# Rescheduling of the expert-routing chain, its position matmuls and the row scatters across the attention steps

A Trainium2 kernel in raw Bass, reviewed for correctness before it was run.

## The reference

~~~python
import numpy as np
import jax
import jax.numpy as jnp
def _softmax(x, axis=-1):
    return jax.nn.softmax(x, axis=axis)
def _gelu(x):
    return jax.nn.gelu(x, approximate=True)
def _silu(x):
    return jax.nn.silu(x)
def _sigmoid(x):
    return jax.nn.sigmoid(x)
def _layernorm(x, axis=-1, eps=1e-05):
    m = jnp.mean(x, axis=axis, keepdims=True)
    v = jnp.var(x, axis=axis, keepdims=True)
    return (x - m) / jnp.sqrt(v + eps)
def _scatter_add(tgt, idx, src, axis=0):
    return tgt.at[idx].add(src)
def _segment_sum(src, seg, n):
    return jax.ops.segment_sum(src, seg, n)
kernel_name = 'mk_xattn_ffn_d1_seqx_r8_f3c8b1'
def setup_inputs(seed: int=0):
    np.random.seed(seed)
    _w = jnp.asarray
    def _rec_inputs():
        import jax
        import jax.numpy as jnp
        _rk = jax.random.key(seed)
        x = -0.0002928 + 1 * jax.random.normal(jax.random.fold_in(_rk, 1), (64, 64, 256), jnp.float32)
        _lenS = 64 - jax.random.randint(jax.random.fold_in(_rk, 7), (64,), 0, max(1, 64 // 4) + 1, jnp.int32)
        _lenS2 = 64 - jax.random.randint(jax.random.fold_in(_rk, 8), (64,), 0, max(1, 64 // 4) + 1, jnp.int32)
        _ctx_2048P = jax.random.normal(jax.random.fold_in(_rk, 11), (64, 16, 256), jnp.float32)
        _ctx_2048c = jax.random.dirichlet(jax.random.fold_in(_rk, 511), 0.3 * jnp.ones((16,), jnp.float32), (64, 64))
        _ctx_2048t = jnp.einsum('bsk,bkd->bsd', _ctx_2048c, _ctx_2048P)
        _ctx_2048t = _ctx_2048t * jax.lax.rsqrt(jnp.mean(jnp.square(_ctx_2048t)) + 1e-12) * 0.953939
        ctx_2048 = -1.39393e-06 + 0.999914 * (_ctx_2048t + 0.3 * jax.random.normal(jax.random.fold_in(_rk, 611), (64, 64, 256), jnp.float32))
        return (x, ctx_2048)
    x, ctx_2048 = _rec_inputs()
    def _L0_xattn_setup():
        import math
        import jax, jax.numpy as jnp
        import numpy as np
        N_HEADS = 8
        CHANNELS = 64
        K_CH = CHANNELS // N_HEADS
        THETA = 10000.0
        def _rope_freqs(length, dim):
            inv_freq = 1.0 / THETA ** (jnp.arange(0, dim, 2, dtype=jnp.float32) / dim)
            f = jnp.arange(length, dtype=jnp.float32)[:, None] * inv_freq[None, :]
            return jnp.concatenate([f, f], axis=-1)
        def _apply_rotary(pos, t):
            half = t.shape[-1] // 2
            rot = jnp.concatenate([-t[..., half:], t[..., :half]], axis=-1)
            return t * jnp.cos(pos) + rot * jnp.sin(pos)
        def _proj(inp, W, b):
            return jnp.einsum('oc,bct->bot', W, inp) + b[None, :, None]
        key = jax.random.key(seed)
        ks = jax.random.split(key, 10)
        B, C, T = (4, CHANNELS, 256)
        bound = math.sqrt(6.0 / (C + C))
        def w(k):
            return jax.random.uniform(k, (C, C), jnp.float32, -bound, bound)
        return {'x': jax.random.normal(ks[0], (B, C, T), jnp.float32), 'c': jax.random.normal(ks[1], (B, C, T), jnp.float32), 'Wq': w(ks[2]), 'bq': jnp.zeros((C,), jnp.float32), 'Wk': w(ks[3]), 'bk': jnp.zeros((C,), jnp.float32), 'Wv': w(ks[4]), 'bv': jnp.zeros((C,), jnp.float32), 'Wo': w(ks[5]), 'bo': jnp.zeros((C,), jnp.float32)}
    _L0_xattn_all = _L0_xattn_setup()
    _L0_xattn_in = {k: v for k, v in _L0_xattn_all.items() if k in ('Wq', 'bq', 'Wk', 'bk', 'Wv', 'bv', 'Wo', 'bo')}
    del _L0_xattn_all
    def _L0_ffn_setup():
        import jax, jax.numpy as jnp
        import numpy as np
        TOPK = 2
        NORM_TOPK = True
        SCALE = 1.0
        EPS = 1e-09
        key = jax.random.key(seed)
        ks = jax.random.split(key, 9)
        h, i, E = (256, 128, 16)
        std = 0.02
        return {'x': jax.random.normal(ks[0], (1, 256, h), jnp.float32), 'Wr': jax.random.normal(ks[1], (E, h), jnp.float32) * std, 'bias': jnp.zeros((E,), jnp.float32), 'Wg': jax.random.normal(ks[2], (E, h, i), jnp.float32) * std, 'Wu': jax.random.normal(ks[3], (E, h, i), jnp.float32) * std, 'Wd': jax.random.normal(ks[4], (E, i, h), jnp.float32) * std, 'sWg': jax.random.normal(ks[5], (h, i), jnp.float32) * std, 'sWu': jax.random.normal(ks[6], (h, i), jnp.float32) * std, 'sWd': jax.random.normal(ks[7], (i, h), jnp.float32) * std}
    _L0_ffn_all = _L0_ffn_setup()
    _L0_ffn_in = {k: v for k, v in _L0_ffn_all.items() if k in ('Wr', 'bias', 'Wg', 'Wu', 'Wd', 'sWg', 'sWu', 'sWd')}
    del _L0_ffn_all
    return {'x': x, 'ctx_2048': ctx_2048, 'L0_xattn_Wq': _L0_xattn_in['Wq'], 'L0_xattn_bq': _L0_xattn_in['bq'], 'L0_xattn_Wk': _L0_xattn_in['Wk'], 'L0_xattn_bk': _L0_xattn_in['bk'], 'L0_xattn_Wv': _L0_xattn_in['Wv'], 'L0_xattn_bv': _L0_xattn_in['bv'], 'L0_xattn_Wo': _L0_xattn_in['Wo'], 'L0_xattn_bo': _L0_xattn_in['bo'], 'L0_ffn_Wr': _L0_ffn_in['Wr'], 'L0_ffn_bias': _L0_ffn_in['bias'], 'L0_ffn_Wg': _L0_ffn_in['Wg'], 'L0_ffn_Wu': _L0_ffn_in['Wu'], 'L0_ffn_Wd': _L0_ffn_in['Wd'], 'L0_ffn_sWg': _L0_ffn_in['sWg'], 'L0_ffn_sWu': _L0_ffn_in['sWu'], 'L0_ffn_sWd': _L0_ffn_in['sWd']}
def reference(x, ctx_2048, L0_xattn_Wq, L0_xattn_bq, L0_xattn_Wk, L0_xattn_bk, L0_xattn_Wv, L0_xattn_bv, L0_xattn_Wo, L0_xattn_bo, L0_ffn_Wr, L0_ffn_bias, L0_ffn_Wg, L0_ffn_Wu, L0_ffn_Wd, L0_ffn_sWg, L0_ffn_sWu, L0_ffn_sWd):
    import jax
    import jax.numpy as jnp
    def _L0_xattn_ref(x, c, Wq, bq, Wk, bk, Wv, bv, Wo, bo):
        import math
        import jax, jax.numpy as jnp
        import numpy as np
        N_HEADS = 8
        CHANNELS = 64
        K_CH = CHANNELS // N_HEADS
        THETA = 10000.0
        def _rope_freqs(length, dim):
            inv_freq = 1.0 / THETA ** (jnp.arange(0, dim, 2, dtype=jnp.float32) / dim)
            f = jnp.arange(length, dtype=jnp.float32)[:, None] * inv_freq[None, :]
            return jnp.concatenate([f, f], axis=-1)
        def _apply_rotary(pos, t):
            half = t.shape[-1] // 2
            rot = jnp.concatenate([-t[..., half:], t[..., :half]], axis=-1)
            return t * jnp.cos(pos) + rot * jnp.sin(pos)
        def _proj(inp, W, b):
            return jnp.einsum('oc,bct->bot', W, inp) + b[None, :, None]
        b, _, t_t = x.shape
        t_s = c.shape[2]
        q_emb = _rope_freqs(t_t, K_CH)
        k_emb = _rope_freqs(t_s, K_CH)
        def split_heads(t):
            return t.reshape(b, N_HEADS, K_CH, t.shape[2]).transpose(0, 1, 3, 2)
        q = split_heads(_proj(x, Wq, bq))
        k = split_heads(_proj(c, Wk, bk))
        v = split_heads(_proj(c, Wv, bv))
        q = _apply_rotary(q_emb, q)
        k = _apply_rotary(k_emb, k)
        scores = jnp.einsum('bhtc,bhsc->bhts', q, k) / math.sqrt(K_CH)
        p_attn = jax.nn.softmax(scores, axis=-1)
        out = jnp.einsum('bhts,bhsc->bhtc', p_attn, v)
        out = out.transpose(0, 1, 3, 2).reshape(b, N_HEADS * K_CH, t_t)
        return _proj(out, Wo, bo)
    def _L0_ffn_ref(x, Wr, bias, Wg, Wu, Wd, sWg, sWu, sWd):
        import jax, jax.numpy as jnp
        import numpy as np
        TOPK = 2
        NORM_TOPK = True
        SCALE = 1.0
        EPS = 1e-09
        b, s, h = x.shape
        E = Wr.shape[0]
        xt = x.reshape(b * s, h)
        logits = xt @ Wr.T + bias
        probs = jax.nn.softmax(logits, axis=-1)
        topk_val, topk_idx = jax.lax.top_k(probs, TOPK)
        if NORM_TOPK:
            w = topk_val / (jnp.sum(topk_val, axis=-1, keepdims=True) + EPS)
        else:
            w = topk_val
        w = w * SCALE
        g = jnp.einsum('th,ehi->tei', xt, Wg)
        u = jnp.einsum('th,ehi->tei', xt, Wu)
        y = jnp.einsum('tei,eih->teh', jax.nn.silu(g) * u, Wd)
        oh = jax.nn.one_hot(topk_idx, E, dtype=x.dtype)
        routed = jnp.einsum('tke,tk,teh->th', oh, w, y)
        shared = jax.nn.silu(xt @ sWg) * (xt @ sWu) @ sWd
        return (routed + shared).reshape(b, s, h)
    x = x + _L0_xattn_ref(_layernorm(x, axis=-1), ctx_2048, L0_xattn_Wq, L0_xattn_bq, L0_xattn_Wk, L0_xattn_bk, L0_xattn_Wv, L0_xattn_bv, L0_xattn_Wo, L0_xattn_bo)
    x = x + _L0_ffn_ref(_layernorm(x, axis=-1), L0_ffn_Wr, L0_ffn_bias, L0_ffn_Wg, L0_ffn_Wu, L0_ffn_Wd, L0_ffn_sWg, L0_ffn_sWu, L0_ffn_sWd)
    return x
_drawn_inputs = setup_inputs
def setup_inputs(seed=0):
    import zlib
    import numpy as np
    out = dict(_drawn_inputs(seed))
    spreads = {'L0_xattn_bq': (0.0, 0.1),
     'L0_xattn_bk': (0.0, 0.676),
     'L0_xattn_bv': (0.0, 0.389),
     'L0_xattn_bo': (0.0, 0.333),
     'L0_ffn_bias': (0.0, 0.8)}
    factors = {'L0_ffn_Wr': 7.57,
     'L0_ffn_Wg': 7.009,
     'L0_ffn_Wu': 6.93,
     'L0_ffn_Wd': 6.93,
     'L0_ffn_sWg': 5.048,
     'L0_ffn_sWu': 4.928,
     'L0_ffn_sWd': 4.959}
    for name, (base, spread) in spreads.items():
        noise = np.random.default_rng([zlib.crc32(name.encode()), seed]).standard_normal(out[name].shape)
        drawn = base * np.exp(spread * noise) if base else spread * noise
        out[name] = jnp.asarray(drawn.astype(out[name].dtype))
    for name, factor in factors.items():
        out[name] = (out[name] * factor).astype(out[name].dtype)
    return out
~~~

## The kernel before

This version passed the check below.

Parts that the change does not touch are left out, as marked.

~~~python
import itertools
from contextlib import ExitStack
import concourse.bass as bass
from concourse import mybir
ALU = mybir.AluOpType
ACT = mybir.ActivationFunctionType
AX = mybir.AxisListType
F32 = mybir.dt.float32
BF16 = mybir.dt.bfloat16
I32 = mybir.dt.int32
class Step:
    def __init__(self, r, i=None, turn=4):
        self.r, self.i, self.turn = r, i, turn
    def batch(self, off=0):
        return self.r + off if self.i is None else self.turn * self.i + (self.r + off)
    def pair(self, off=0):
        h = (self.r + off) // 2
        return h if self.i is None else self.turn // 2 * self.i + h
    def mod(self, n, off=0):
        return (self.r + off) % n
    def odd_pair(self, off=0):
        return (self.r + off) // 2 % 2
    def value(self, per_batch, add):
        v = per_batch * self.r + add
        return v if self.i is None else (self.turn * per_batch) * self.i + v
    def pairs(self, off, per=1, add=0):
        v = per * ((self.r + off) // 2) + add
        return v if self.i is None else (self.turn // 2 * per) * self.i + v
    def turns(self, off, n, per, add=0):
        v = per * ((self.r + off) // n) + add
        return v if self.i is None else (self.turn // n * per) * self.i + v
    def has(self, off, n=64):
        return self.i is not None or 0 <= self.r + off < n
def wait(eng, sem, value, most=None):
    if isinstance(value, int):
        if most is not None:
            value = min(value, most)
        if value <= 0:
            return
    eng.wait_ge(sem, value)
def xattn_moe(nc, x, ctx_in, w6, bias6, rope, ident_in, w_router, b_router, w_gu, w_down,
              shared_gu, shared_down, counts, below, out):
    NB, C, T = 64, 64, 256
    P = 128
    H, D = 8, 8
    ORDER = (0, 2, 4, 6, 1, 3, 5, 7)
    NP = NB // 2
    PARTS = 3
    KR = PARTS * PARTS * D
    MROW = 96
    SCALE = float(D) ** -0.5
    EPS = 1e-5
    E, I = 16, 128
    TT = NP
    NS = 80
    ROW = T + 4
    BIG = 1024.0
    REGION = 4224
    BLANK = E * REGION
    RING = 12
    GROUP = 4
    SIZES = (4,) * 7 + (2, 2)
    GROUPS = len(SIZES)
    W = GROUP * E
    def first_of(g):
        return sum(SIZES[:g])
    def ranked(g, ops):
        return 1 + sum(16 + n for n in SIZES[:g]) + ops
    def placed(g, k):
        return ranked(g, 12 + SIZES[g] + 2 * k + 2)
    EARLY = 18
    SPOTS = ((64, 3), (64, 5), (64, 7), (65, 3), (65, 6), (66, 3), (68, 1), (68, 4), (68, 6), (69, 1), (69, 4),
             (69, 6), (70, 0), (70, 2), (70, 4), (70, 6), (71, 0), (71, 2), (71, 4), (71, 6), (72, 0))
    LATE_COPY = 28
    slots = nc.dram_tensor("slots", (BLANK + P, ROW), F32, kind="Internal").ap()
    results = nc.dram_tensor("results", (2 * TT * P, T), F32, kind="Internal").ap()
    SLOTS = PARTS + 2 * PARTS - 1
    scratch = nc.dram_tensor("parts", (NB, SLOTS, C, T), BF16, kind="Internal").ap()
    with ExitStack() as stack:
        def sb(name, shape, dt=F32):
            return stack.enter_context(nc.sbuf_tensor(name, shape, dt))
        def psum(name):
            return stack.enter_context(nc.psum_tensor(name, [P, 512], F32))
        def sem(name):
            return stack.enter_context(nc.semaphore(name))
        X = sb("X", [P, NP, T])
        ctx_kv = sb("ctx_kv", [P, 4, T])
# ... lines 88 to 105 left out
        QK = sb("QK", [P, 8, H, T], BF16)
        Q = [QK[:, i] for i in range(4)]
        K = [QK[:, 4 + i] for i in range(4)]
        M = sb("M", [P, 2, 2 * H])
# ... lines 110 to 112 left out
        V = [wide[:, 1024 * i:1024 * i + 1024].rearrange("p (s b h e) -> p s b h e", s=2, b=2, h=H) for i in range(2)]
        Pr = [sb(f"Pr{i}", [P, 2 * T]) for i in range(H)]
        Vcols = [wide[:, 1024 * i:1024 * i + 1024] for i in range(2)]
        O = sb("O", [P, T])
        rden = sb("rden", [P, 16])
        On = [sb(f"On{i}", [P, 2, P]) for i in range(2)]
        OT = sb("OT", [P, T])
# ... lines 120 to 122 left out
        newton = sb("newton", [P, 3])
        ring = sb("ring", [P, RING, ROW])
        xT_all = sb("xT_all", [P, TT, 2, P])
        xTs = [xn[:, i].rearrange("p (c n) -> p c n", c=2) for i in range(2)]
# ... lines 127 to 136 left out
        LG = sb("LG", [P, TT * E])
        route_sb = sb("route_sb", [P, 8, W])
        GE, PA, PB, OH0, OH1, MM = [route_sb[:, i] for i in range(6)]
        CU = [route_sb[:, 6 + i] for i in range(2)]
        ix = sb("ix", [P, 2, GROUP])[:]
        m1 = sb("m1", [P, 2, TT])[:]
        slot = sb("slot", [P, 2, TT], I32)
        small = sb("small", [P, 12, E])
        base, total, n_f, end, le, per, ones = [small[:, i] for i in range(7)]
        n_i, fill_at = small[:, 7].bitcast(I32), small[:, 8].bitcast(I32)
        tab_f = sb("tab_f", [P, 4])
# ... lines 148 to 170 left out
        S_BANK = (taken[:H], taken[H:])
        S_BACK = [[next(d for d in range(1, 9) if taken[H * m + k - d] == taken[H * m + k]) for k in range(H)]
# ... lines 173 to 267 left out
        FIRST, LAST = -8, 73
        DRAIN = 64
        LOOP = None
# ... lines 271 to 283 left out
        PAD = 64
        MINUS = -1.0058441162109375
        Qf, Kf = [q.bitcast(F32) for q in Q], [k.bitcast(F32) for k in K]
        def shared_tile(at, k):
            return SPOTS.index((at.r, k)) if (at.r, k) in SPOTS else -1
        def fill_rows(half, engine):
            _, rows = nc.values_load_multi_w_load_instructions(
                fill_at[0:1, E // 2 * half:E // 2 * (half + 1)], engines=[engine], min_val=0, max_val=BLANK - P,
# ... lines 292 to 297 left out
        def _(sp):
# ... lines 299 to 308 left out
            def alone(sem_, value):
                wait(sp, sem_, known(value))
            def known(index):
                if not isinstance(index, int):
                    sp.compute_val(index)
                return index
            def load(dst, sems, at, off, pair):
                p = at.odd_pair(off)
                sp.dma_start(dst[:, p:p + 1, :].rearrange("p a t -> p (a t)"),
# ... lines 318 to 342 left out
            def step(at):
# ... lines 344 to 382 left out
                if at.has(5):
                    pair = known(at.pair(5))
                    alone(s_pt, at.value(1, 6))
                    n, qk_ = at.mod(4, 5), at.mod(2, 5)
                    dst = scratch.rearrange("(n b) s c t -> n b c s t", b=2)
                    for half in range(2):
                        to = dst[bass.ds(pair, 1), half:half + 1].rearrange("n b c s t -> (n b c) s t")
                        own = parts[C * half:C * half + C, at.odd_pair(5), qk_]
                        sp.dma_start(to[:, PARTS * qk_:PARTS * qk_ + PARTS], own).then_inc(s_ptw[n], 16)
                        if qk_:
# ... lines 393 to 397 left out
            def feed(at):
                if at.has(0, NS):
                    read = known(at.value(1, -7))
                    row = early[at.r] if at.i is None and at.r < 8 else nc.values_load(first_row[0:1, bass.ds(at.batch(), 1)], engines=[mybir.EngineType.SP],
                                         min_val=0, max_val=BLANK,
                                         skip_runtime_bounds_check_because="at most the blank tile's row by its minimum")
# ... lines 404 to 411 left out
            sp.wait_ge(s_fill, 16 * (E + 1))
            sp.wait_ge(s_PV, 2 * NB)
            steps(sp, feed, 0, (8, 72), NS, 8)
            for i in range(8):
# ... lines 416 to 434 left out
        def _(pool):
# ... lines 436 to 438 left out
            for n, (piece, fill) in enumerate(pieces):
                wait(pool, s_zero, n)
                nc.gpsimd.memset(piece, fill).then_inc(s_zero, 1)
            pool.wait_ge(s_zero, len(pieces))
            nc.gpsimd.memset(blank, 0.0).then_inc(s_blank, 1)
            pool.wait_ge(s_blank, 1)
            nc.gpsimd.iota(blank[:, T:T + 1].bitcast(mybir.dt.int32), pattern=[[0, 1]], base=2 * TT * P,
                           channel_multiplier=1).then_inc(s_blank, 1)
            pool.wait_ge(s_blank, 2)
            nc.gpsimd.memset(ring[:, :, T + 1:ROW], 0.0).then_inc(s_id, 1)
            nc.gpsimd.iota(tile_no[:, 0:1].bitcast(I32), pattern=[[0, 1]], base=0,
                           channel_multiplier=1).then_inc(s_const, 1)
            numbered = [1]
            def number(g, k):
                first = GROUP * g % RING
                if GROUP * g < LATE_COPY:
                    wait(pool, (s_second, s_first)[k], 16 * GROUP * (g - 2 if k == 0 else g + 1))
                else:
                    first = (first + GROUP * k) % RING
                    wait(pool, s_second, 16 * GROUP * (g - 2 + k))
                nc.gpsimd.iota(ring[:, first:first + GROUP, T:T + 1].bitcast(I32), pattern=[[1, GROUP], [0, 1]],
                               base=TT * P * k + GROUP * P * g, channel_multiplier=GROUP).then_inc(s_id, 1)
                numbered[0] += 1
                pool.wait_ge(s_id, numbered[0])
            def scatter(g, k, first, end):
                pool.wait_ge(s_rt, placed(g, k))
                if k == 1 and first >= LATE_COPY:
                    pool.wait_ge(s_xc, (end - LATE_COPY) // 2)
                for n in range(first, end):
                    row = (n + GROUP * k if n >= LATE_COPY else n) % RING
                    pool.indirect_dma_start(
                        out=slots, out_offset=bass.IndirectOffsetOnAxis(ap=slot[:, k, n:n + 1], axis=0),
                        in_=ring[:, row, :], in_offset=None).then_inc((s_first, s_second)[k], 16)
            def step(at):
                g, half = (at.r - 15) // 8, (at.r - 15) % 8 // 2
                if at.r % 2 == 1 and 0 <= g < 6:
                    if half % 2 == 0:
                        number(g, half // 2)
                    n = GROUP * g + 2 * (half % 2)
                    scatter(g, half // 2, n, n + 2)
                if at.r == 63:
                    number(7, 0)
                    number(7, 1)
                if at.r in (63, 65):
                    k = (at.r - 63) // 2
                    number(6, k)
                    scatter(6, k, 24, 28)
                if at.r == 67:
                    for k in range(2):
                        scatter(7, k, 28, 30)
                if at.r % 2 == 0 and at.has(-4):
                    p = at.odd_pair(-4)
                    y, t = vv[:, p, 3:4], newton[:, 0:1]
                    wait(pool, s_guess, at.pairs(-4, add=1))
                    nc.gpsimd.tensor_tensor(y, vv[:, p, 0:1], newton[:, 1:2], ALU.pow).then_inc(s_nw, 1)
                    wait(pool, s_nw, at.pairs(-4, 3, 1))
                    nc.gpsimd.tensor_tensor(t, mv2[:, p, 0:1], y, ALU.mult).then_inc(s_nw, 1)
                    wait(pool, s_nw, at.pairs(-4, 3, 2))
                    nc.gpsimd.tensor_tensor(vv[:, p, 0:1], newton[:, 2:3], t, ALU.subtract).then_inc(s_nw, 1)
                if at.has(6):
                    p, h = at.odd_pair(6), at.mod(2)
                    wait(pool, s_rope, at.value(1, 7))
                    wait(pool, s_pt, at.value(1, 5))
                    nc.gpsimd.tensor_tensor(qk[:, h], rc[:, h], rs[:, h], ALU.add).then_inc(s_qk, 1)
                    wait(pool, s_ptw[at.mod(4, 6)], at.turns(6, 4, 64 if h else 32))
                    nc.gpsimd.tensor_tensor(parts[:, p, h, 0, :], rc[:, h], rs[:, h], ALU.add).then_inc(s_p1, 1)
                    wait(pool, s_p1, at.value(1, 7))
                    nc.gpsimd.tensor_tensor(rest[:, h], qk[:, h], parts[:, p, h, 0, :], ALU.subtract).then_inc(s_r1, 1)
                    nc.gpsimd.tensor_tensor(parts[:, p, h, 1, :], qk[:, h], parts[:, p, h, 0, :],
                                            ALU.subtract).then_inc(s_p2, 1)
                if at.has(2):
                    c = at.mod(2)
                    wait(pool, s_red, at.value(8, 24))
                    wait(pool, s_TM, at.value(1, 1))
                    nc.gpsimd.tensor_tensor(Mb[:, c, 0, :], M[:, c, :], newton[:, 2:3].to_broadcast([P, 2 * H]),
                                            ALU.subtract).then_inc(s_hi, 1)
                    wait(pool, s_hi, at.value(1, 3))
                    nc.gpsimd.tensor_tensor(Mb[:, c, 1, :], M[:, c, :], Mb[:, c, 0, :],
                                            ALU.subtract).then_inc(s_msp, 1)
                if at.has(6):
                    p, h = at.odd_pair(6), at.mod(2)
                    wait(pool, s_p2, at.value(1, 7))
                    nc.gpsimd.tensor_tensor(parts[:, p, h, 2, :], rest[:, h], parts[:, p, h, 1, :],
                                            ALU.subtract).then_inc(s_pt, 1)
            steps(pool, step)
            for k in range(2):
                scatter(8, k, 30, 32)
            def put(at):
                if at.has(-4, NS):
                    if at.i is not None:
                        pool.compute_val(at.value(1, -3))
                    apart(pool)
                    wait(pool, s_ye, at.value(1, -3))
                    pool.indirect_dma_start(
                        out=results, out_offset=bass.IndirectOffsetOnAxis(
                            ap=ids_out[:, at.mod(8, -4):at.mod(8, -4) + 1], axis=0),
                        in_=ys[at.mod(8, -4)], in_offset=None,
                        bounds_check=2 * TT * P - 1, oob_is_err=False).then_inc(s_put[at.mod(8, -4)], 16)
            steps(pool, put, 0, (8, 80), NS + 4, 8)
        @block.scalar
        def _(act):
# ... lines 540 to 546 left out
            def step(at):
                if at.i is None and at.r == -5:
                    act.wait_ge(s_pad, 3)
                    for i in range(1, 4):
                        nc.scalar.activation(Qf[i][PAD:P], Qf[0][PAD:P], ACT.Copy).then_inc(s_padc, 1)
                        nc.scalar.activation(Kf[i][PAD:P], Kf[0][PAD:P], ACT.Copy).then_inc(s_padc, 1)
                if at.i is None and at.r == -2:
                    act.wait_ge(s_mv1, NP)
                    nc.scalar.activation(std1[:, 4:NP], mv1[:, 4:NP, 1], ACT.Sqrt, bias=eps[:, 0:1]).then_inc(s_std1, 1)
                for k in range(H):
                    if at.has(0):
                        wait(act, s_ST, at.value(8, k + 1))
                        if k % 4 == 0:
                            wait(act, s_PV, at.value(2, -1 + k // 4))
                        nc.scalar.activation(Pr[k][:], bank_st[k % 2][:], ACT.Exp, scale=SCALE).then_inc(s_exp, 1)
                    if k == 1 and at.r % 2 == 0 and at.has(6):
                        p, pair = at.odd_pair(6), at.pair(6)
                        act.wait_ge(s_rstd1, 1 if at.i is None and pair < 4 else 2)
                        wait(act, s_proj, at.value(1, 3))
                        apart(act)
                        nc.scalar.activation(xn[:, p, :], X[:, bass.ds(pair, 1), :].rearrange("p a t -> p (a t)"),
                                             ACT.Identity, scale=rstd1[:, bass.ds(pair, 1)],
                                             bias=shift1[:, bass.ds(pair, 1)]).then_inc(s_xn, 1)
                    if k == 6 and at.r % 2 == 0 and at.has(-4):
                        p = at.odd_pair(-4)
                        wait(act, s_nw, at.pairs(-4, 3, 3))
                        wait(act, s_second, at.pairs(-4, 16, 16 - 16 * RING))
                        apart(act)
                        nc.scalar.activation(ring[:, at.pair(-4) % RING, 0:T], X[:, bass.ds(at.pair(-4), 1), :].rearrange("p a t -> p (a t)"),
                                             ACT.Identity, scale=vv[:, p, 3:4], bias=vv[:, p, 0:1]).then_inc(s_xs, 1)
                        if at.r in (64, 66):
                            first = (LATE_COPY + at.r - 64) % RING
                            act.wait_ge(s_id, 15)
                            act.wait_ge(s_xs, at.pair(-4) + 1)
                            nc.scalar.activation(ring[:, first + GROUP:first + GROUP + 2, 0:T],
                                                 ring[:, first:first + 2, 0:T], ACT.Copy).then_inc(s_xc, 1)
                    if k == 2 and at.has(1):
                        m = at.mod(2, 1)
                        wait(act, s_TM, at.value(1, 2))
                        wait(act, s_mr[m], at.turns(1, 2, 16))
                        nc.scalar.activation(Mt[:, m, :], bank_a[:].bitcast(BF16)[0:4 * H, 0:P], ACT.Copy).then_inc(s_tme, 1)
                    if k == 2 and at.has(-1):
                        wait(act, s_PV, at.value(2, 0))
                        wait(act, s_T1, at.value(1, -1))
                        nc.scalar.activation(O[:], bank_o[:, 0:T], ACT.Copy).then_inc(s_Oe, 1)
                    if k == 0 and at.r % 2 == 1 and at.has(1):
                        wait(act, s_vp, at.pairs(1, add=1))
                        wait(act, s_PV, at.pairs(1, 4, -4))
                        nc.scalar.activation(
                            V[at.odd_pair(1)][:].rearrange("p s b h e -> p (s b h) e")[:, :, 0:D],
                            bank_a[:].rearrange("p (g e) -> p g e", e=D)[:, 0:32, :], ACT.Copy).then_inc(s_Ve, 1)
                    if k == 7 and at.r % 2 == 0 and at.has(-2):
                        wait(act, s_BT, at.pairs(-2, add=1))
                        wait(act, s_WO, at.pairs(-2))
                        nc.scalar.activation(OT[:], bank_b[:, 0:T], ACT.Copy).then_inc(s_BTe, 1)
                    if k == 0 and at.r % 2 == 0 and at.has(-6):
                        wait(act, s_xt, at.pairs(-6, add=1))
                        nc.scalar.activation(xT_all[:, at.pair(-6)], bank_b[:, 0:2 * P].rearrange("p (c n) -> p c n", c=2),
                                             ACT.Copy).then_inc(s_xte, 1)
                    n = shared_tile(at, k)
                    if 0 <= n < EARLY:
# ... lines 608 to 617 left out
            def tile(at, n, base):
                if at.has(0, n):
                    implied(act, at, s_g, at.value(1, base - 1))
                    wait(act, s_t, at.value(1, base + 1))
                    nc.scalar.activation(xTs[at.mod(2)][:], tile_bank[at.mod(2)][:, 0:2 * P]
                                         .rearrange("p (c n) -> p c n", c=2), ACT.Copy).then_inc(s_te, 1)
                if at.has(-3, n):
                    if at.i is None and at.r == 3:
# ... lines 626 to 628 left out
                    nc.scalar.activation(aT[at.mod(2, -3)][:, 0:P], mid_bank[at.mod(2, -3)][:, 0:P],
                                         ACT.Copy).then_inc(s_he, 1)
                if at.has(-1, n):
                    if at.i is None and at.r == 1:
# ... lines 633 to 642 left out
        def _(dve):
# ... lines 644 to 646 left out
            for piece, fill in ((Qf[0][PAD:P], 0.0), (Kf[0][PAD:MROW], 0.0), (Kf[0][MROW:P], MINUS)):
                nc.vector.memset(piece, fill).then_inc(s_pad, 1)
            def stats(first, end):
                for p in range(first, end + 1):
                    if p < end:
                        if p % 4 == 0 or p == first:
                            dve.wait_ge(s_x[p // 4], 16)
                        wait(dve, s_mv1, p - 1)
                        nc.vector.bn_stats(st1[:, p % 2, :], X[:, p, :]).then_inc(s_st1, 1)
                    if p > first:
                        dve.wait_ge(s_st1, p)
                        nc.vector.bn_aggr(mv1[:, p - 1, :], st1[:, (p - 1) % 2, :]).then_inc(s_mv1, 1)
            def scales(first, end):
                dve.wait_ge(s_std1, 1 if first == 0 else 2)
                nc.vector.reciprocal(rstd1[:, first:end], std1[:, first:end]).then_inc(s_rc1, 1)
                dve.wait_ge(s_rc1, 1 if first == 0 else 2)
                nc.vector.scalar_tensor_tensor(shift1[:, first:end], mv1[:, first:end, 0], -1.0,
                                               rstd1[:, first:end], ALU.mult, ALU.mult).then_inc(s_rstd1, 1)
            stats(0, 4)
            dve.wait_ge(s_w, 48)
# ... lines 667 to 671 left out
            def then(ins):
                done[0] += 1
                ins.then_inc(s_rt, 1)
                dve.wait_ge(s_rt, done[0])
            def by_expert(t):
                return t[:].rearrange("p (n e) -> p n e", e=E)
# ... lines 678 to 681 left out
            def constants():
# ... lines 683 to 686 left out
                nc.vector.tensor_copy(tile_no[:, 1:2], tile_no[:, 0:1].bitcast(I32))
                nc.vector.tensor_copy(CU[0][0:1, 0:E], base[0:1]).then_inc(s_rt, 1)
            def route(g, n):
                first, size = first_of(g), SIZES[g]
# ... lines 691 to 695 left out
                logits, chosen = ((LG[:, E * first:E * first + cols], oh0), (pa, oh1), (None, None), (None, None))[k]
                wait(dve, s_rt, ranked(g, n))
                if n == 0:
                    wait(dve, s_lge, first + size)
# ... lines 700 to 715 left out
                if n >= 12 and last < 0:
                    j = n - 12
                    to = cu[:, E * j + E:E * j + 2 * E] if j < size - 1 else CU[(g + 1) % 2][:, 0:E]
                    op = nc.vector.tensor_tensor(to, cu[:, E * j:E * j + E], MM[:, E * j:E * j + E], ALU.add)
                if last in (0, 2):
                    wait(dve, s_pos, g + 1)
                    if g == GROUPS - 1:
                        dve.wait_ge(s_carry, 1)
                    op = nc.vector.tensor_tensor((pb, ge)[last // 2], position, (oh0, oh1)[last // 2], ALU.mult)
                if last in (1, 3):
                    op = nc.vector.tensor_reduce(slot[:, last // 2, tiles], by_expert((pb, ge)[last // 2]), AX.X, ALU.max)
                op.then_inc(s_rt, 1)
            DUE = {(64, 6): (7, range(0, 3)), (64, 7): (7, range(3, 6)), (65, 5): (7, range(6, 10)),
                   (65, 7): (7, range(10, 14)), (66, 4): (7, range(14, 16)), (66, 5): (7, range(16, 18)),
                   (68, 3): (8, range(0, 4)), (68, 5): (8, range(4, 8)), (68, 7): (8, range(8, 12)),
                   (69, 0): (8, range(12, 14)), (69, 3): (8, range(14, 18))}
            def due(at, k):
                g, phase = (at.r - 12) // 8, (at.r - 12) % 8
                if (at.r, k) in DUE:
                    return DUE[at.r, k]
                if not 0 <= g < 7:
                    return g, ()
                if phase == 0:
                    return g, range(2 * k - 6, 2 * k - 4) if k >= 3 else ()
                return g, {(1, 0): (10, 11), (1, 1): (12, 13), (1, 2): (14, 15), (1, 7): (16, 17),
                           (2, 0): (18, 19)}.get((phase, k), ())
            def shared_products(n, first, end):
                if first <= n - 1 < end:
                    j = n - 1
                    wait(dve, s_sd, j - 1)
                    wait(dve, s_ssi, j + 1)
                    nc.vector.tensor_tensor(aT[j % 2][:, 0:P], sg[:, j % 2, 0:I], up_bank[j % 2][:, I:2 * I],
                                            ALU.mult).then_inc(s_sa, 1)
                if first <= n - 3 < end:
                    j = n - 3
                    wait(dve, s_sd, j + 1)
                    nc.vector.tensor_tensor(X[:, j, :], X[:, j, :], down_bank[j % 2][:, 0:T],
                                            ALU.add).then_inc(s_sx, 1)
            def tables(n):
# ... lines 755 to 765 left out
                if n == 4:
                    nc.vector.tensor_scalar(per, n_f, -float(P), float(REGION), ALU.mult, ALU.add)
                    op = nc.vector.tensor_tensor_scan(end, ones, n_f, 0.0, ALU.mult, ALU.add)
                if n == 5:
                    op = nc.vector.tensor_scalar(le, end, tile_no[:, 1:2], None, ALU.is_le)
                if n == 6:
                    nc.vector.tensor_reduce(tab_f[:, 2:3], le, AX.X, ALU.add)
# ... lines 773 to 782 left out
            TABLES = {(69, 5): (0, 1, 2), (69, 7): (3, 4, 5), (70, 1): (6, 7), (70, 3): (8, 9)}
            rest_of_pairs = {-6: (4, 6), -5: (6, 14), -4: (14, 23), -3: (23, NP)}
            def step(at):
                for k in range(H):
# ... lines 787 to 798 left out
                    if k == 2 and at.r % 2 == 1 and at.has(-3):
                        pair = at.pair(-3)
                        xp = X[:, bass.ds(pair, 1), :].rearrange("p a t -> p (a t)")
                        wait(dve, s_WO, at.pairs(-3, add=1))
                        nc.vector.scalar_tensor_tensor(xp, bank_b[:, 0:T], beff[:, 0:1], xp,
                                                       ALU.add, ALU.add).then_inc(s_x2, 1)
                    if k == 3 and at.r % 2 == 1 and at.has(-3):
                        nc.vector.bn_stats(st2[:], X[:, bass.ds(at.pair(-3), 1), :]
                                           .rearrange("p a t -> p (a t)")).then_inc(s_st2, 1)
                    if k == 4 and at.r % 2 == 1 and at.has(-3):
# ... lines 809 to 856 left out
                    if (at.r, k) == (71, 1):
                        dve.wait_ge(s_PV, 2 * NB)
                        dve.wait_ge(s_BT, NP)
                        nc.vector.tensor_tensor(prob[:, 1, :], m1[:, 1, :], m1[:, 0, :], ALU.subtract)
# ... lines 861 to 914 left out
        def _(pe):
# ... lines 916 to 922 left out
            def readers(at, bank):
# ... lines 924 to 928 left out
                return ((s_rope, at.value(1, 6), NB), (s_BTe, at.pairs(last, add=1), NP),
                        (s_x2, at.pairs(-4 if even else -5, add=1), NP),
                        (s_xte, at.pairs(norm if even else -7, add=1), NP), (s_lge, at.pairs(norm, add=1), NP))
            def shared_matmuls(n, first, end):
                if first <= n < end:
                    wait(pe, s_sa, n - 1)
# ... lines 935 to 946 left out
            def values(at, group):
# ... lines 948 to 953 left out
                for chunk in range(2):
                    for j in range(4):
                        first = 32 * (H * (2 * chunk + b) + 2 * j + group) - (D + 1) * group
                        last = nc.tensor.matmul(bank_o[32 * j:32 * j + 32, 0:T],
                                                Vcols[at.odd_pair(off)][:, first:first + 32],
                                                Pr[4 * group + j][:, T * chunk:T * chunk + T],
                                                start=(group == 0 and chunk == 0), stop=(group == 1 and chunk == 1))
                last.then_inc(s_PV, 1)
            def step(at):
                even = at.r % 2 == 0
                for k in range(H):
                    if at.has(2):
                        c = at.mod(4, 2)
                        if k == 0:
                            v = 32 * ((at.r + 2) // 4 + 1)
                            wait(pe, s_stk[c], v if at.i is None else 32 * at.i + v)
                        wait(pe, s_red, at.value(8, 16 + k + 1 - S_BACK[at.mod(2)][k]))
                        for t in range(2):
# ... lines 972 to 975 left out
                    if k == 4 and at.has(6):
                        p = at.odd_pair(6)
                        if even:
                            wait(pe, s_xn, at.pairs(6, add=1))
                            held(at, bank_b, (s_lge, at.pairs(-6, add=1), NP))
                        else:
                            wait(pe, s_ck[p], at.turns(5, 4, 16, 16))
                            held(at, bank_b, (s_x2, at.pairs(-3, add=1), NP))
                        source = xn if even else ctx_k
                        for r in range(2):
                            last = nc.tensor.matmul(bank_b[:, T * r:T * r + T], w[:, r if even else 2 + r, :],
                                                    source[:, p, :], start=True, stop=True)
                        last.then_inc(s_proj, 1)
                    if at.has(0):
                        c = at.mod(4)
                        if k == 0:
                            m = at.mod(2)
                            v = 16 * (at.r // 2 + 1)
                            wait(pe, s_mr[m], v if at.i is None else 32 * at.i + v)
                        wait(pe, s_exp, at.value(8, k - 1))
                        for s in range(2):
# ... lines 997 to 999 left out
                        last.then_inc(s_ST, 1)
                    if not even and k == 1 and at.has(-3):
                        held(at, bank_b, (s_BTe, at.pairs(-3, add=1), NP))
                        nc.tensor.matmul(bank_b[:, 0:T], w[:, 5, :], OT[:], start=True, stop=True).then_inc(s_WO, 1)
                    if even and k == 2 and at.has(-6):
                        if at.i is None and at.r == 6:
                            pe.wait_ge(s_wr, 64)
                        held(at, bank_b, (s_xte, at.pairs(-6, add=1), NP))
                        for c in range(2):
                            last = nc.tensor.matmul(bank_b[:, 0:E], xT_all[:, at.pair(-6), c, :], wr[:, c, :],
                                                    start=(c == 0), stop=(c == 1))
                        last.then_inc(s_lg, 1)
                    if k == 2 and at.has(1):
                        wait(pe, s_msp, at.value(1, 2))
                        if at.r % 8 == 6 and at.r >= 14:
                            wait(pe, s_rt, placed((at.r - 14) // 8, 1) - 1)
                        held(at, bank_a, (s_On, at.value(1, -1), NB) if even else (s_Ve, at.pairs(1, add=1), NP))
                        nc.tensor.transpose(bank_a[:].bitcast(BF16)[0:4 * H, 0:P],
                                            Mb[:, at.mod(2, 1)].rearrange("p a h -> p (a h)"),
                                            ident_b[:]).then_inc(s_TM, 1)
                    if k == 2 and at.has(-1):
                        values(at, 1)
                    if k == 4 and at.has(-1):
                        wait(pe, s_Oe, at.value(1, 0))
                        held(at, bank_a, (s_tme, at.value(1, 2), NB))
                        for t in range(2):
                            last = nc.tensor.transpose(bank_a[:, P * t:P * t + P], O[:, P * t:P * t + P], ident[:])
                        last.then_inc(s_T1, 1)
# ... lines 1028 to 1037 left out
                    if even and k == 7 and at.has(2):
# ... lines 1039 to 1044 left out
                            last = nc.tensor.matmul(bank_a[:, P * s:P * s + P], ctx_v[:, p, P * s:P * s + P],
                                                    w[:, 4, :], start=True, stop=True)
                        last.then_inc(s_vp, 1)
                    if not even and k == 7 and at.has(-5):
                        wait(pe, s_xs, at.pairs(-5, add=1))
                        held(at, bank_b, (s_rope, at.value(1, 7), NB))
                        if at.i is None:
                            wait(pe, s_x2, at.pairs(-3, add=1), NP)
                        for c in range(2):
                            last = nc.tensor.transpose(bank_b[:, P * c:P * c + P],
                                                       ring[:, at.pair(-5) % RING, P * c:P * c + P], ident[:])
                        last.then_inc(s_xt, 1)
                    g = {(66, 1): 7, (69, 2): 8}.get((at.r, k), (at.r - 13) // 8 if at.r % 8 == 5 and k == 6 else -1)
                    if (at.r, k) in ((66, 1), (69, 2)) or 0 <= g < 7:
                        cols = E * SIZES[g]
                        wait(pe, s_rt, ranked(g, 12 + SIZES[g]))
                        held(at, bank_a, (s_On, at.value(1, 0), NB))
                        nc.tensor.matmul(bank_a[:, 0:cols], low[:, 0, :], MM[:, 0:cols], start=True, stop=False)
                        nc.tensor.matmul(bank_a[:, 0:cols], low[:, 1, :], CU[g % 2][:, 0:cols], start=False,
                                         stop=True).then_inc(s_pos, 1)
                        if g == GROUPS - 1:
                            nc.tensor.matmul(bank_a[:, 256 - E:256], low[:, 1, :], CU[(g + 1) % 2][:, 0:E],
                                             start=True, stop=True).then_inc(s_carry, 1)
                    if (at.r, k) == (70, 5):
                        pe.wait_ge(s_tab, 10)
                        for c in range(2):
# ... lines 1071 to 1145 left out
def kernel(**inputs):
# ... lines 1147 to 1149 left out
    H, D, T = 8, 8, 256
# ... lines 1151 to 1161 left out
    ang = np.arange(T, dtype=np.float32)[None, :] * np.tile(freq, 2)[:, None]
    sign = np.where(np.arange(D) < D // 2, -1.0, 1.0).astype(np.float32)[:, None]
    one = np.stack([np.cos(ang), np.sin(ang) * sign], axis=1).astype(np.float32)
    rope = np.tile(np.repeat(one, H, axis=0), (2, 1, 1))
    arrays = {"x_dram": x, "ctx_dram": ctx, "w6": np.ascontiguousarray(w6),
              "bias6": np.ascontiguousarray(np.tile(b6, (2, 1))), "rope": np.ascontiguousarray(rope),
              "ident_dram": np.eye(128, dtype=np.float32)}
    m = {n: np.asarray(inputs["L0_ffn_" + n]) for n in ("Wr", "bias", "Wg", "Wu", "Wd", "sWg", "sWu", "sWd")}
    E, P = 16, 128
# ... lines 1171 to 1173 left out
    arrays |= {
        "w_router": np.ascontiguousarray(m["Wr"].T), "b_router": np.tile(m["bias"][None], (P, 1)),
        "w_gu": np.concatenate([m["Wg"], m["Wu"]], axis=2), "w_down": np.ascontiguousarray(m["Wd"]),
        "s_gu": np.concatenate([m["sWg"], m["sWu"]], axis=1), "s_down": np.ascontiguousarray(m["sWd"]),
        "counts": np.tile(counts, (P, 1)), "below": below,
    }
    nc = bacc.Bacc("TRN2", target_bir_lowering=False, num_devices=1)
    args = [nc.dram_tensor(n, a.shape, mybir.dt.from_np(a.dtype), kind="ExternalInput").ap() for n, a in arrays.items()]
    out = nc.dram_tensor("out", (4096, T), F32, kind="ExternalOutput").ap()
# ... lines 1183 to 1186 left out
~~~

## The change

The change spreads the routing operations of groups 0 to 5 on the Vector engine over about six steps instead of two, so that they interleave with attention work instead of bunching up. The position matmuls on the Tensor engine move four steps later for groups 0 to 5. The Pool engine's numbering and scatters are driven by an explicit table and placed after the Newton work, the scatters before step 64 behind a wait on the attention product. The late copy of ring rows and the semaphore counts that guard it are adjusted to the new order.

~~~diff
--- before.py
+++ after.py
@@ -71,8 +71,9 @@
     EARLY = 18
     SPOTS = ((64, 3), (64, 5), (64, 7), (65, 3), (65, 6), (66, 3), (68, 1), (68, 4), (68, 6), (69, 1), (69, 4),
              (69, 6), (70, 0), (70, 2), (70, 4), (70, 6), (71, 0), (71, 2), (71, 4), (71, 6), (72, 0))
     LATE_COPY = 28
+    PLACED = [(8 * g + 17, 6) for g in range(6)] + [(61, 6), (66, 1), (69, 2)]
     slots = nc.dram_tensor("slots", (BLANK + P, ROW), F32, kind="Internal").ap()
     results = nc.dram_tensor("results", (2 * TT * P, T), F32, kind="Internal").ap()
     SLOTS = PARTS + 2 * PARTS - 1
     scratch = nc.dram_tensor("parts", (NB, SLOTS, C, T), BF16, kind="Internal").ap()
@@ -448,8 +449,20 @@
             nc.gpsimd.memset(ring[:, :, T + 1:ROW], 0.0).then_inc(s_id, 1)
             nc.gpsimd.iota(tile_no[:, 0:1].bitcast(I32), pattern=[[0, 1]], base=0,
                            channel_multiplier=1).then_inc(s_const, 1)
             numbered = [1]
+            STORES = {}
+            for g in range(5):
+                for k in range(2):
+                    STORES[8 * g + 19 + 4 * k] = [("number", g, k, 0, 0), ("store", g, k, 4 * g, 4 * g + 2)]
+                    STORES[8 * g + 21 + 4 * k] = [("store", g, k, 4 * g + 2, 4 * g + 4)]
+            STORES[59] = [("number", 5, 0, 0, 0), ("store", 5, 0, 20, 22)]
+            STORES[60] = [("store", 5, 0, 22, 24)]
+            STORES[62] = [("number", 5, 1, 0, 0), ("store", 5, 1, 20, 22)]
+            STORES[63] = [("store", 5, 1, 22, 24), ("number", 6, 0, 0, 0), ("store", 6, 0, 24, 26)]
+            STORES[64] = [("store", 6, 0, 26, 28)]
+            STORES[65] = [("number", 7, 0, 0, 0), ("number", 7, 1, 0, 0), ("number", 6, 1, 0, 0), ("store", 6, 1, 24, 28)]
+            STORES[67] = [("store", 7, 0, 28, 30), ("store", 7, 1, 28, 30)]
             def number(g, k):
                 first = GROUP * g % RING
                 if GROUP * g < LATE_COPY:
                     wait(pool, (s_second, s_first)[k], 16 * GROUP * (g - 2 if k == 0 else g + 1))
@@ -469,24 +482,8 @@
                     pool.indirect_dma_start(
                         out=slots, out_offset=bass.IndirectOffsetOnAxis(ap=slot[:, k, n:n + 1], axis=0),
                         in_=ring[:, row, :], in_offset=None).then_inc((s_first, s_second)[k], 16)
             def step(at):
-                g, half = (at.r - 15) // 8, (at.r - 15) % 8 // 2
-                if at.r % 2 == 1 and 0 <= g < 6:
-                    if half % 2 == 0:
-                        number(g, half // 2)
-                    n = GROUP * g + 2 * (half % 2)
-                    scatter(g, half // 2, n, n + 2)
-                if at.r == 63:
-                    number(7, 0)
-                    number(7, 1)
-                if at.r in (63, 65):
-                    k = (at.r - 63) // 2
-                    number(6, k)
-                    scatter(6, k, 24, 28)
-                if at.r == 67:
-                    for k in range(2):
-                        scatter(7, k, 28, 30)
                 if at.r % 2 == 0 and at.has(-4):
                     p = at.odd_pair(-4)
                     y, t = vv[:, p, 3:4], newton[:, 0:1]
                     wait(pool, s_guess, at.pairs(-4, add=1))
@@ -494,8 +491,15 @@
                     wait(pool, s_nw, at.pairs(-4, 3, 1))
                     nc.gpsimd.tensor_tensor(t, mv2[:, p, 0:1], y, ALU.mult).then_inc(s_nw, 1)
                     wait(pool, s_nw, at.pairs(-4, 3, 2))
                     nc.gpsimd.tensor_tensor(vv[:, p, 0:1], newton[:, 2:3], t, ALU.subtract).then_inc(s_nw, 1)
+                for what, g, k, first, end in STORES.get(at.r, ()):
+                    if what == "number":
+                        number(g, k)
+                    else:
+                        if first < end and at.r < 64:
+                            wait(pool, s_PV, at.value(2, 0))
+                        scatter(g, k, first, end)
                 if at.has(6):
                     p, h = at.odd_pair(6), at.mod(2)
                     wait(pool, s_rope, at.value(1, 7))
                     wait(pool, s_pt, at.value(1, 5))
@@ -573,14 +577,14 @@
                         wait(act, s_second, at.pairs(-4, 16, 16 - 16 * RING))
                         apart(act)
                         nc.scalar.activation(ring[:, at.pair(-4) % RING, 0:T], X[:, bass.ds(at.pair(-4), 1), :].rearrange("p a t -> p (a t)"),
                                              ACT.Identity, scale=vv[:, p, 3:4], bias=vv[:, p, 0:1]).then_inc(s_xs, 1)
-                        if at.r in (64, 66):
-                            first = (LATE_COPY + at.r - 64) % RING
-                            act.wait_ge(s_id, 15)
-                            act.wait_ge(s_xs, at.pair(-4) + 1)
-                            nc.scalar.activation(ring[:, first + GROUP:first + GROUP + 2, 0:T],
-                                                 ring[:, first:first + 2, 0:T], ACT.Copy).then_inc(s_xc, 1)
+                    if k == 7 and at.r in (65, 66):
+                        first = (LATE_COPY + 2 * (at.r - 65)) % RING
+                        act.wait_ge(s_id, 16)
+                        act.wait_ge(s_xs, first + 26)
+                        nc.scalar.activation(ring[:, first + GROUP:first + GROUP + 2, 0:T],
+                                             ring[:, first:first + 2, 0:T], ACT.Copy).then_inc(s_xc, 1)
                     if k == 2 and at.has(1):
                         m = at.mod(2, 1)
                         wait(act, s_TM, at.value(1, 2))
                         wait(act, s_mr[m], at.turns(1, 2, 16))
@@ -724,22 +728,25 @@
                     op = nc.vector.tensor_tensor((pb, ge)[last // 2], position, (oh0, oh1)[last // 2], ALU.mult)
                 if last in (1, 3):
                     op = nc.vector.tensor_reduce(slot[:, last // 2, tiles], by_expert((pb, ge)[last // 2]), AX.X, ALU.max)
                 op.then_inc(s_rt, 1)
-            DUE = {(64, 6): (7, range(0, 3)), (64, 7): (7, range(3, 6)), (65, 5): (7, range(6, 10)),
+            DUE = {(60, 3): (6, range(0, 2)), (60, 5): (6, range(2, 4)), (60, 6): (6, range(4, 6)),
+                   (60, 7): (6, range(6, 8)), (61, 0): (6, range(8, 10)), (61, 1): (6, range(10, 12)),
+                   (61, 5): (6, range(12, 16)), (61, 7): (6, range(16, 18)), (62, 0): (6, range(18, 20)),
+                   (64, 6): (7, range(0, 3)), (64, 7): (7, range(3, 6)), (65, 5): (7, range(6, 10)),
                    (65, 7): (7, range(10, 14)), (66, 4): (7, range(14, 16)), (66, 5): (7, range(16, 18)),
                    (68, 3): (8, range(0, 4)), (68, 5): (8, range(4, 8)), (68, 7): (8, range(8, 12)),
                    (69, 0): (8, range(12, 14)), (69, 3): (8, range(14, 18))}
+            SPREAD = {(0, 6): (0,), (0, 7): (1,), (1, 0): (2,), (1, 1): (3,), (1, 6): (4,), (1, 7): (5,),
+                      (2, 1): (6,), (2, 6): (7,), (2, 7): (8,), (3, 0): (9,), (3, 1): (10,), (3, 7): (11,),
+                      (4, 1): (12,), (4, 6): (13,), (4, 7): (14,), (5, 0): (15,), (5, 7): (16, 17), (6, 0): (18, 19)}
             def due(at, k):
-                g, phase = (at.r - 12) // 8, (at.r - 12) % 8
                 if (at.r, k) in DUE:
                     return DUE[at.r, k]
-                if not 0 <= g < 7:
-                    return g, ()
-                if phase == 0:
-                    return g, range(2 * k - 6, 2 * k - 4) if k >= 3 else ()
-                return g, {(1, 0): (10, 11), (1, 1): (12, 13), (1, 2): (14, 15), (1, 7): (16, 17),
-                           (2, 0): (18, 19)}.get((phase, k), ())
+                for g in range(6):
+                    if (at.r - 12 - 8 * g, k) in SPREAD:
+                        return g, SPREAD[at.r - 12 - 8 * g, k]
+                return 0, ()
             def shared_products(n, first, end):
                 if first <= n - 1 < end:
                     j = n - 1
                     wait(dve, s_sd, j - 1)
@@ -1010,10 +1017,10 @@
                                                     start=(c == 0), stop=(c == 1))
                         last.then_inc(s_lg, 1)
                     if k == 2 and at.has(1):
                         wait(pe, s_msp, at.value(1, 2))
-                        if at.r % 8 == 6 and at.r >= 14:
-                            wait(pe, s_rt, placed((at.r - 14) // 8, 1) - 1)
+                        if (at.r - 1, 6) in PLACED:
+                            wait(pe, s_rt, placed(PLACED.index((at.r - 1, 6)), 1) - 1)
                         held(at, bank_a, (s_On, at.value(1, -1), NB) if even else (s_Ve, at.pairs(1, add=1), NP))
                         nc.tensor.transpose(bank_a[:].bitcast(BF16)[0:4 * H, 0:P],
                                             Mb[:, at.mod(2, 1)].rearrange("p a h -> p (a h)"),
                                             ident_b[:]).then_inc(s_TM, 1)
@@ -1053,10 +1060,10 @@
                         for c in range(2):
                             last = nc.tensor.transpose(bank_b[:, P * c:P * c + P],
                                                        ring[:, at.pair(-5) % RING, P * c:P * c + P], ident[:])
                         last.then_inc(s_xt, 1)
-                    g = {(66, 1): 7, (69, 2): 8}.get((at.r, k), (at.r - 13) // 8 if at.r % 8 == 5 and k == 6 else -1)
-                    if (at.r, k) in ((66, 1), (69, 2)) or 0 <= g < 7:
+                    g = PLACED.index((at.r, k)) if (at.r, k) in PLACED else -1
+                    if g >= 0:
                         cols = E * SIZES[g]
                         wait(pe, s_rt, ranked(g, 12 + SIZES[g]))
                         held(at, bank_a, (s_On, at.value(1, 0), NB))
                         nc.tensor.matmul(bank_a[:, 0:cols], low[:, 0, :], MM[:, 0:cols], start=True, stop=False)
~~~

## The check

The check is the build for the chip, then a run in the instruction-level simulator with its race detector on. The run must end, and the outputs must be finite and agree with the reference within bounds. The ways it can end:

A. it passes
B. a data race: two accesses to the same memory (SBUF, PSUM or DRAM) that nothing orders, a PSUM bank conflict among them
C. a semaphore race: a wait that different increments can meet, or an increment or clear that is not ordered with a wait and can change what the wait sees
D. deadlock or hang: instructions wait on each other for ever, whether the build finds the cycle, the simulator stops, or the run times out
E. NaN or inf turns up in an output or on the way
F. wrong values: finite, but they differ from the reference by more than the check allows
G. a read of memory that was never written or still holds another tile's data, or an access out of bounds
H. the build refuses the kernel: no space, an operand or instruction that the hardware rules do not allow, or a check of the builder such as low-precision accumulation
I. the chip stops the program with an error

## The review, before the run

**Routing chain on DVE.** `SPREAD` holds every n from 0 to 19 once, in order, from (0,6) to (6,0). Group g ends at step 8g+18 and group g+1 starts at 8g+20. Group 5 ends at 58, and group 6's `DUE` entries run 0..19 from (60,3) to (62,0). Each operation still waits `ranked(g, n)`, so `s_rt` rises one by one as before. At n=0 the wait on `s_lge` comes at k=6, later than the old k=3. Group 6 keeps k=3.

**Position in `bank_a`.**
- For g<6 PE writes at (8g+17, 6), after `ranked(g, 16)`; n=15 is due at (8g+17, 0).
- DVE reads `position` at (8g+17, 7) and (8g+18, 0).
- The next writer of the bank is the transpose at step 8g+18, k=2. `(at.r - 1, 6) in PLACED` selects steps 18, 26, …, 58 and 62, and the wait `placed(g, 1) - 1` covers n=18, the last reader.
- The shift is four steps, so parity and the surrounding `held` pattern are unchanged.
- `CU` alternates by group. `MM` and the unused `CU` half are rewritten only after DVE has waited on `s_pos`.

**`s_id` count.** The sequence is the memset 1, groups 0–4 up to 11, (5,0) 12, (5,1) 13, (6,0) 14, (7,0) 15, (7,1) 16, (6,1) 17. The late copy needs number(7,1), and `act.wait_ge(s_id, 16)` matches it.

**Late copy, the place that deserves the least trust.**
- At 65 it moves rows 4,5 to 8,9; at 66 it moves rows 6,7 to 10,11.
- The sources are tiles 28–31. `first + 26` gives 30 and 32, the exact `s_xs` counts, and both are produced earlier in ACT's own order.
- The destinations held tiles 20–23. number(7,1) waits `s_second` at 384, which is all 24 second stores issued so far. number(5,1) waited `s_first` at 384. Both kinds of reader are therefore finished.
- `s_xc` reaches 1 and 2, as the late scatters need.
- The Pool steps up to number(7,1) wait for nothing that ACT does after (65,7), so there is no cycle.

**Ring reuse.** ACT writes pair p at step 2p+4 and needs the second store of tile p-12. Tile 4g is issued at 8g+23 and needed at 8g+28. Tile 4g+3 is issued at 8g+25 and needed at 8g+34. The slack is at least five steps. number(g,1) has already waited for the first stores, so a finished second store implies a finished first store.

**In-flight counts.** Every number(g,1) for g up to 6 sees exactly 64(g+1) first-store increments issued. number(6,0) now waits 256 with 384 issued. That gap of 128 is the one number(5,0) had in the passing version (192 with 320 issued).

**New `s_PV` wait.** It asks for 2r, which PE reaches at step r, k=2. Up to step 61, Pool's later work in the same step already waits for `s_rope` at r+7, which traces to the projection at k=4, or for `s_red` at 8r+24, which needs the k=7 products. Up to there the new wait therefore adds no stronger dependency. The k=2 transpose needs `s_msp` only from Pool step r-1. Newton now precedes the stores, so ACT's `s_nw` wait is not delayed. At 62 PE also waits for DVE (62,0), and that needs nothing further from Pool.

**Store readiness.** placed(g,0) is ready at 8g+17 and used at 8g+19; placed(g,1) is ready at 8g+18 and used at 8g+23 (62 for g = 5). Group 6 is ready at 61/62 and used at 63/65. Group 7 is ready at 66 and used at 67. Each tile is stored once per choice, and groups 0–7 cover 0–29 before the final 30–31.

**Shapes and numerics.** The arithmetic, row ids and slices are unchanged. The id column T is disjoint from columns 0:T.

Remaining risk lies in omitted code that may assume the old routing steps.

A 0.86, B 0.04, C 0.02, D 0.04, E 0.005, F 0.02, G 0.005, H 0.01, I 0.00

Forecast: A

## The result

The version failed with a semaphore race.

~~~text
SemaphoreRace: Activation (I-3773) waits for semaphore $204 s_second >= 16, which can be met by Pool (I-1808) (incremented it to 16) and also by Pool (I-1855) (incremented it to 64): on hardware the wait may pass after either.
~~~

## The repair

A later version passed the same check. Against the failing version:

~~~diff
--- before.py
+++ after.py
@@ -480,18 +480,20 @@
                 for n in range(first, end):
                     row = (n + GROUP * k if n >= LATE_COPY else n) % RING
                     pool.indirect_dma_start(
                         out=slots, out_offset=bass.IndirectOffsetOnAxis(ap=slot[:, k, n:n + 1], axis=0),
                         in_=ring[:, row, :], in_offset=None).then_inc((s_first, s_second)[k], 16)
             def step(at):
                 if at.r % 2 == 0 and at.has(-4):
                     p = at.odd_pair(-4)
                     y, t = vv[:, p, 3:4], newton[:, 0:1]
+                    if at.pair(-4) % GROUP == 0:
+                        wait(pool, s_second, 16 * (at.pair(-4) - RING + GROUP))
                     wait(pool, s_guess, at.pairs(-4, add=1))
                     nc.gpsimd.tensor_tensor(y, vv[:, p, 0:1], newton[:, 1:2], ALU.pow).then_inc(s_nw, 1)
                     wait(pool, s_nw, at.pairs(-4, 3, 1))
                     nc.gpsimd.tensor_tensor(t, mv2[:, p, 0:1], y, ALU.mult).then_inc(s_nw, 1)
                     wait(pool, s_nw, at.pairs(-4, 3, 2))
                     nc.gpsimd.tensor_tensor(vv[:, p, 0:1], newton[:, 2:3], t, ALU.subtract).then_inc(s_nw, 1)
                 for what, g, k, first, end in STORES.get(at.r, ()):
                     if what == "number":
                         number(g, k)
@@ -568,19 +570,19 @@
                         act.wait_ge(s_rstd1, 1 if at.i is None and pair < 4 else 2)
                         wait(act, s_proj, at.value(1, 3))
                         apart(act)
                         nc.scalar.activation(xn[:, p, :], X[:, bass.ds(pair, 1), :].rearrange("p a t -> p (a t)"),
                                              ACT.Identity, scale=rstd1[:, bass.ds(pair, 1)],
                                              bias=shift1[:, bass.ds(pair, 1)]).then_inc(s_xn, 1)
                     if k == 6 and at.r % 2 == 0 and at.has(-4):
                         p = at.odd_pair(-4)
                         wait(act, s_nw, at.pairs(-4, 3, 3))
-                        wait(act, s_second, at.pairs(-4, 16, 16 - 16 * RING))
+                        wait(act, s_second, 16 * (at.pair(-4) // GROUP * GROUP - RING + GROUP))
                         apart(act)
                         nc.scalar.activation(ring[:, at.pair(-4) % RING, 0:T], X[:, bass.ds(at.pair(-4), 1), :].rearrange("p a t -> p (a t)"),
                                              ACT.Identity, scale=vv[:, p, 3:4], bias=vv[:, p, 0:1]).then_inc(s_xs, 1)
                     if k == 7 and at.r in (65, 66):
                         first = (LATE_COPY + 2 * (at.r - 65)) % RING
                         act.wait_ge(s_id, 16)
                         act.wait_ge(s_xs, first + 26)
                         nc.scalar.activation(ring[:, first + GROUP:first + GROUP + 2, 0:T],
                                              ring[:, first:first + 2, 0:T], ACT.Copy).then_inc(s_xc, 1)
~~~

## Which parts matter

Each of these was run through the same check:

- only the part of the repair at lines 489 to 489 (from `wait(pool, s_guess, at.pairs(-4, add=1))`) of the failing version: passed the check
- only the part of the repair at lines 577 to 577 (from `wait(act, s_second, at.pairs(-4, 16, 16 - 16 * RING))`) of the failing version: passed the check

## Why

The fault lies in a line that the change did not edit, ACT's guard before it overwrites a ring row: `wait(act, s_second, at.pairs(-4, 16, 16 - 16 * RING))`. With `RING` at 12 this asks for 16·(p−11) when pair p is written at step 2p+4, k=6. Only p=12, at step 28, asks for 16, so that is the wait in the message. It is meant to say that tile 0's second store has finished.

By step 28 the new table has issued four second stores. `STORES[23]` issues tiles 0 and 1, and `STORES[25]` issues tiles 2 and 3. All four raise `s_second` by 16, to a total of 64, and the next second store comes only at step 31. Counting in order, the increment to 16 is tile 0's and the increment to 64 is tile 3's. Nothing before the wait orders ACT after these completions. ACT has just waited on `s_nw`, but Pool has not yet waited for those stores or for any store that it issued after them. A threshold of 16 against 64 outstanding can therefore be met by a store other than tile 0's. Groups 1 to 4 repeat the pattern. Group g's second stores go out at 8g+23 and 8g+25, and ACT's first wait for them is at 8g+28.

The same ACT line passed before. There, group g's second stores went out at 8g+19 and 8g+21. `number(g+1, 1)` then ran at 8g+27 and waited until every first store of group g+1 had finished. Those stores sit behind group g's second stores on the same Pool queue. Pool's Newton work at 8g+28 carried that knowledge to ACT through `s_nw`. The change moves `number(g+1, 1)` to 8g+31 for g up to 3 and to step 62 for g = 4, three and two steps after ACT's wait. That this was the order the checker credited is an inference: it fits every group, but no run isolates it.

The repair has two parts, and each alone passed.

- **Pool part.** Before the Newton work of every fourth pair, Pool waits `16 * (at.pair(-4) - RING + GROUP)`. For p=12 that is 64, the sum of all second stores issued so far. ACT's `s_nw` wait follows it, so ACT's old threshold is already settled for pairs 12 to 15.
- **ACT part.** The threshold becomes `16 * (at.pair(-4) // GROUP * GROUP - RING + GROUP)`, which is 64 for pairs 12 to 15. Nothing short of all four stores can reach it. No group 1 second store can help: Pool's stores at step 31 wait on `s_PV` 62, and PE reaches that only after its step-29 wait on `s_xs` 13, which ACT raises after this very wait.

Both are cures, since each waits for the whole sum in flight; together they are redundant. By the code, the new `s_PV` wait, the moved Newton block, `PLACED`, `SPREAD` and the `s_id` change neither raise `s_second` nor order ACT after the four stores; none of them was run apart.

The evidence does not settle why the message names 64 rather than 32 or 48. Nor does it show whether moving `number(g+1, 1)` back before 8g+28 would suffice (not run).

## On a chip

It could do harm on a chip. By the Trainium skill's page "DMA: Bandwidth & Descriptors", DMAs in flight that share a semaphore can fill a count with one another's per-engine increments, so `s_second` could reach 16 while part of tile 0's row is still unread, and ACT would overwrite that row with pair 12. The stores are issued at least three steps earlier, so it may be rare; no chip run is shown.

## The review in hindsight

The review reached the right buffer under "Ring reuse" and closed it with "The slack is at least five steps." That treats distance in the schedule as order. It also took `s_second` at 16 to mean that tile 0's store had finished, without asking which stores could supply the 16.

The numbers were already in the paragraph: "Tile 4g is issued at 8g+23 and needed at 8g+28", and "Tile 4g+3 is issued at 8g+25". So, for g = 0, four stores worth 64 can be outstanding against a wait of 16, with no Pool wait on them in between.

The "In-flight counts" paragraph made exactly that comparison of issued against waited, but only for the waits in `number`. Applied to `wait(act, s_second, at.pairs(-4, 16, 16 - 16 * RING))`, it would have given 16 against 64. Comparing the old and new step of `number(g+1, 1)`, 8g+27 and 8g+31 (62 for g = 4), against ACT's 8g+28 would have shown a possible source of order being lost.

The place named as least trustworthy, the late copy, was not where it failed, and C was given 0.02.

## What to carry to other kernels

When several DMAs in flight raise one semaphore, a wait for part of their sum does not name the first of them; check that the wait asks for the whole sum that can have been raised by then, or that an earlier wait already covers the count. When a change moves issues or waits between steps, recount every wait on those semaphores, including the unedited ones on other engines: the largest total that can be outstanding against the threshold. Steps of slack in the schedule are not an ordering.
